# A change to a kernel

A Trainium2 kernel in raw Bass. Each change is traced through the code before it is run; then its result is given, and at the end why.

## The inputs

From the reference program:

~~~python
kernel_name = 'mk_perceiver_d1_seqx_r4_3a2d67'
~~~

The reference program's inputs, by name, type and shape:

~~~text
x: float32 [64, 64, 256]
ctx_1024: float32 [64, 256, 256]
L0_xattn_Wq: float32 [256, 256]
L0_xattn_bq: float32 [256]
L0_xattn_Wk: float32 [256, 256]
L0_xattn_bk: float32 [256]
L0_xattn_Wv: float32 [256, 256]
L0_xattn_bv: float32 [256]
L0_xattn_Wo: float32 [256, 256]
L0_xattn_bo: float32 [256]
L0_attn_w_qkv: float32 [256, 768]
L0_attn_b_qkv: float32 [768]
L0_attn_w_out: float32 [256, 256]
L0_attn_b_out: float32 [256]
L0_ffn_w_gate: float32 [1024, 256]
L0_ffn_w_up: float32 [1024, 256]
L0_ffn_w_down: float32 [256, 1024]
~~~

## The kernel

This version passes the check below. Parts that the changes do not touch are left out, as marked.

~~~python
import concourse.bass as bass
from concourse import mybir
from collections import namedtuple
from contextlib import ExitStack
F32 = mybir.dt.float32
BF16 = mybir.dt.bfloat16
F32R = mybir.dt.float32r
ALU = mybir.AluOpType
ACT = mybir.ActivationFunctionType
AX = mybir.AxisListType
P = 128
L = 64
S = 256
D = 256
H = 16
E = D // H
KT = D // P
# ... lines 18 to 23 left out
def block_kernel(nc, x, ctx_t, wq, bq, wk, bk, wv, bv, wo, bo, w_qkv, b_qk, b_v2, w_out, b_out,
                 w_gate, w_up, w_down, ident, q_mask, q_mask4, h_mask, causal, out):
# ... lines 26 to 31 left out
    with ctx:
        def sb(name, shape, dt=F32):
            return ctx.enter_context(nc.sbuf_tensor(name, shape, dt))
        def sem(name):
            return ctx.enter_context(nc.semaphore(name))
# ... lines 37 to 39 left out
        qm_sb = sb("qm_sb", [P, 2])
# ... lines 41 to 43 left out
        minus_half = sb("minus_half", [P, 1])
# ... lines 45 to 47 left out
        nmr = sb("nmr", [P, 1])
        wq_sb = sb("wq_sb", [P, KT, D])
        wqh, wql = sb("wqh", [P, KT, D], F32R), sb("wql", [P, KT, D], F32R)
        wk_sb = sb("wk_sb", [P, KT, D])
        wv_sb = sb("wv_sb", [P, KT, D])
        wkh, wkl = sb("wkh", [P, KT, D], F32R), sb("wkl", [P, KT, D], F32R)
        wvh, wvl = sb("wvh", [P, KT, D], F32R), sb("wvl", [P, KT, D], F32R)
        wo_sb = sb("wo_sb", [P, KT, D])
        bq_sb = sb("bq_sb", [P, KT])
        bk_sb = sb("bk_sb", [P, KT])
# ... lines 58 to 73 left out
        x_sb = [sb(f"x_sb{j}", [P, D]) for j in range(2)]
# ... lines 75 to 78 left out
        x1h, x1l = sb("x1h", [P, KT, 2 * P], F32R), sb("x1l", [P, KT, 2 * P], F32R)
        qb = [sb(f"qb{m}", [P, 4, 2, L]) for m in range(KT)]
# ... lines 81 to 112 left out
        w_sum = sb("w_sum", [P, 3])
        ones = sb("ones", [P, P])
        w_mean = sb("w_mean", [P, 3])
        w_scale = sb("w_scale", [P, 3])
        amax = sb("amax", [P, 1])
        amaxc = sb("amaxc", [P, 1])
        ascale = sb("ascale", [P, 1])
        fgu = [sb(f"fgu{s}", [P, 2]) for s in range(2)]
        xq = sb("xq", [P, D])
        xqT = sb("xqT", [P, KT, P], BF16)
        hid = [probs[:, 4 * s:4 * s + 4, :].rearrange("p a b -> p (a b)") for s in range(2)]
        hmax = sb("hmax", [P, 1])
        hmaxc = sb("hmaxc", [P, 1])
        hscale = sb("hscale", [P, 1])
        fd = [sb(f"fd{s}", [P, 1]) for s in range(2)]
        hq = [sb(f"hq{s}", [P, INNER]) for s in range(2)]
        hqT = sb("hqT", [P, IT, P], BF16)
        y_sb = [sb(f"y_sb{s}", [P, D]) for s in range(2)]
# ... lines 131 to 136 stand in the diff
        w3_in = [sem(f"w3_in{i}") for i in range(3)]
        const_set = sem("const_set")
# ... lines 139 to 145 stand in the diff
                (bv2_sb[:], on_all(b_v2)), (wout_sb[:], k_of(w_out)),
                (bout_sb[:], on_all(b_out)), (qm4_sb[:], q_mask4),
                (ca_sb[:], causal)]
        SET3 = [(w_raw[0].rearrange("p (k n) -> p k n", k=KT), k_of(w_gate)),
                (w_raw[1].rearrange("p (k n) -> p k n", k=KT), k_of(w_up)),
                (w_raw[2].rearrange("p (k n) -> p k n", k=IT), k_of(w_down))]
        x_in = [sem(f"x_in{j}") for j in range(2)]
        c_in = [sem(f"c_in{s}") for s in range(2)]
        stats = sem("stats")
        rstd_done = sem("rstd_done")
        xn_done = sem("xn_done")
        xb_done = sem("xb_done")
        xt_mm = sem("xt_mm")
        xt_ev = sem("xt_ev")
# ... lines 160 to 165 stand in the diff
        k_mm = sem("k_mm")
        k_ev = sem("k_ev")
        wh_split = sem("wh_split")
        wl_split = sem("wl_split")
        v_mm = sem("v_mm")
        v_ev = sem("v_ev")
        s_mm = sem("s_mm")
        max_done = sem("max_done")
        exp_done = sem("exp_done")
        inv_done = sem("inv_done")
        rm_done = sem("rm_done")
        r_mm = sem("r_mm")
        r_ev = sem("r_ev")
        t_mm = sem("t_mm")
        pt_dve = sem("pt_dve")
        pt_act = sem("pt_act")
        pv_mm = sem("pv_mm")
        op_done = sem("op_done")
        o_ev = sem("o_ev")
        y_mm = sem("y_mm")
        y_ev = sem("y_ev")
        kp, vp, op, mp = bank[0], bank[1], bank[2], bank[3]
        sp = bank[4:8]
        k_ps = kp.rearrange("p (m s) -> p m s", m=KT)
        v_ps = vp.rearrange("p (m s) -> p m s", m=2)
        o_ps = op[:, 0:KT * P].rearrange("p (m h q) -> p m h q", m=KT, h=2)
        r_ps = op[:, D:2 * D].rearrange("p (k t) -> p k t", k=KT)
# ... lines 193 to 199 stand in the diff
        def pt_count(t, s, g):
            if (s, g) in ((0, 0), (0, 2), (1, 0)):
                return pt_dve, t * 3 + ((0, 0), (0, 2), (1, 0)).index((s, g)) + 1
            return pt_act, t * 5 + ((0, 1), (0, 3), (1, 1), (1, 2), (1, 3)).index((s, g)) + 1
        def pe_xt(pe, t, to):
            pe.wait_ge(xn_done, t + 1)
            if not isinstance(t, int) or t > 2:
                pe.wait_ge(y_ev, t - 2)
# ... lines 208 to 213 stand in the diff
                cols = slice(m * P, (m + 1) * P)
                for i, (w, x) in enumerate(((wqh, x1h), (wqh, x1l), (wql, x1h))):
                    for k in range(KT):
                        last = nc.tensor.matmul(q_ps[:, m, :], w[:, k, cols], x[:, k, :],
                                                start=i + k == 0, stop=i == 2 and k == KT - 1)
            last.then_inc(q_mm, 1)
        def pe_k(pe, t, s):
            b = t * 2 + s
            pe.wait_ge(ch_done, b + 1)
            pe.wait_ge(cl_done, b + 1)
            pe.wait_ge(k_ev, b)
            for m in range(KT):
                cols = slice(m * P, (m + 1) * P)
                for n, (w, c) in enumerate(((wkh, ch), (wkh, cl), (wkl, ch))):
                    for k in range(KT):
                        last = nc.tensor.matmul(k_ps[:, m, :], w[:, k, cols], c[s][:, k, :],
                                                start=n + k == 0, stop=n == 2 and k == KT - 1)
            last.then_inc(k_mm, 1)
        def pe_v(pe, t, s, halves=(0, 1)):
            b = t * 2 + s
            if 0 in halves:
                pe.wait_ge(ch_done, b + 1)
                pe.wait_ge(cl_done, b + 1)
                pe.wait_ge(v_ev, b)
            for kh in halves:
                keys = slice(kh * P, (kh + 1) * P)
                for n, (c, w) in enumerate(((ch, wvh), (ch, wvl), (cl, wvh))):
                    for k in range(KT):
                        last = nc.tensor.matmul(v_ps[:, kh, :], c[s][:, k, keys], w[:, k, :],
                                                start=n + k == 0, stop=n == 2 and k == KT - 1)
            if 1 in halves:
                last.then_inc(v_mm, 1)
        def pe_scores(pe, t, s, n, j):
# ... lines 247 to 253 stand in the diff
                        pe.wait_ge(moved, count)
                    rows = slice(32 * c, 32 * c + 32)
                    last = nc.tensor.matmul(sp[c][:, m * S:(m + 1) * S],
                                            qb[m][rows, 2 * j + s, :, :].rearrange("p h q -> p (h q)"),
                                            k_sb[rows, m, :], start=True, stop=True)
                    if m == KT - 1:
                        last.then_inc(s_mm, 1)
        def pe_transpose(pe, t, s, groups=range(4)):
            b = t * 2 + s
            for g in groups:
                pe.wait_ge(exp_done, b * 8 + 2 * g + 2)
                for u in range(2):
                    for kh in range(2):
                        c = (2 * u + kh) * P
                        last = nc.tensor.transpose(sp[g][:, c:c + P],
                                                   probs[:, 2 * g + u, kh * P:(kh + 1) * P], id_sb[:])
                last.then_inc(t_mm, 1)
# ... lines 271 to 276 left out
        def pe_pv(pe, t, s, ahead2=True):
            b = t * 2 + s
            if s == 0 and ahead2:
                pe.wait_ge(x1h_done, t + 3)
# ... lines 281 to 301 left out
        def dve_stats(v, ln, t, src, arrived=None):
            dve_mean(v, ln, t, src, arrived)
            dve_vare(v, ln, t)
        def dve_mean(v, ln, t, src, arrived=None):
# ... lines 306 to 308 left out
            v.wait_ge(ln.xn_done, t)
            nc.vector.bn_stats(stat[:], src).then_inc(ln.stats, 1)
            v.drain()
            nc.vector.bn_aggr(mv[:], stat[:]).then_inc(ln.stats, 1)
        def dve_vare(v, ln, t):
            v.wait_ge(ln.stats, t * 3 + 2)
            v.wait_ge(ln.rstd_done, t)
            nc.vector.tensor_scalar(vare[:], mv[:, 1:2], EPS, None, ALU.add).then_inc(ln.stats, 1)
        def dve_xn(v, ln, t, src, free, per_tile=1):
            v.wait_ge(ln.rstd_done, t + 1)
            v.wait_ge(free, t * per_tile)
            nc.vector.tensor_scalar(xn[:], src, mv[:, 0:1], rstd[:, 0:1],
                                    ALU.subtract, ALU.mult).then_inc(ln.xn_done, 1)
        def dve_v(v, t, s):
            v.wait_ge(v_mm, t * 2 + s + 1)
            nc.vector.tensor_tensor(v_sb[s][:], v_ps, bv_sb[:].unsqueeze(1).to_broadcast([P, 2, D]),
                                    ALU.add).then_inc(v_ev, 1)
        def dve_k(v, t, s):
# ... lines 327 to 332 stand in the diff
            for m in range(KT):
                for h in range(2):
                    nc.vector.tensor_scalar(
                        qb[m][:, :, h, :], q_ps[:, m, :].rearrange("p (a q) -> p a q", a=4),
                        bq_sb[:, m:m + 1], qm_sb[:, h:h + 1], ALU.add,
                        ALU.mult).then_inc(qb_done, 1)
        def dve_pt(v, t, s, groups):
            b = t * 2 + s
            for g in groups:
                v.wait_ge(t_mm, b * 4 + g + 1)
                nc.vector.tensor_copy(probsT[:, 2 * g:2 * g + 2, :, :].rearrange("p a b c -> p (a b c)"),
                                      sp[g]).then_inc(pt_dve, 1)
        def dve_inverse(v, t, s):
            b = t * 2 + s
            v.wait_ge(exp_done, b * 8 + 8)
            v.wait_ge(rm_done, b)
            nc.vector.reciprocal(rinv[:], rsum[:]).then_inc(inv_done, 1)
        def dve_o(v, t, s):
# ... lines 351 to 353 left out
            v.wait_ge(o_ev, b)
            nc.vector.tensor_tensor(o_prod[:], o_ps, r_sb[:], ALU.mult).then_inc(op_done, 1)
            v.wait_ge(op_done, b + 1)
            nc.vector.tensor_tensor(oT[:, :, s * L:(s + 1) * L], o_prod[:, :, 0, :],
                                    o_prod[:, :, 1, :], ALU.add).then_inc(o_ev, 1)
        def dve_y(v, t):
            v.wait_ge(y_mm, t + 1)
            v.wait_ge(xb_done, t + 1)
            r = x_all[:, bass.ds(t, 1), :].rearrange("p a d -> p (a d)")
            nc.vector.tensor_tensor(r, y_ps, r, ALU.add).then_inc(y_ev, 1)
        def dve_max(v, t, s):
            b = t * 2 + s
            for g in range(4):
                v.wait_ge(s_mm, b * 4 + g + 1)
                nc.vector.tensor_reduce(nmax[:, 2 * g:2 * g + 2],
                                        sp[g].rearrange("p (u s) -> p u s", u=2), AX.X, ALU.max,
                                        negate=True).then_inc(max_done, 1)
        def act_xt(a, t, n, j, turned):
            a.wait_ge(xt_mm, t + 1)
            a.wait_ge(x1l_done, t)
            nc.scalar.activation(xnT[:], turned, ACT.Copy).then_inc(xt_ev, 1)
            a.wait_ge(q_mm, n)
            nc.scalar.activation(x1h[:, :, j * P:(j + 1) * P], turned, ACT.Copy).then_inc(x1h_done, 1)
        def act_c(a, t, s):
            a.wait_ge(c_in[s], (t + 1) * 16)
            if not isinstance(t, int) or t > 0:
                a.wait_ge(v_mm, t * 2 + s - 1)
                a.wait_ge(k_mm, t * 2 + s - 1)
            nc.scalar.activation(ch[s][:], c_sb[s][:], ACT.Copy).then_inc(ch_done, 1)
        def act_pt(a, t, s):
            b = t * 2 + s
            for g in ((1, 3), (1, 2, 3))[s]:
                a.wait_ge(t_mm, b * 4 + g + 1)
                nc.scalar.activation(probsT[:, 2 * g:2 * g + 2, :, :].rearrange("p a b c -> p (a b c)"),
                                     sp[g], ACT.Copy).then_inc(pt_act, 1)
        def act_r(a, t, s):
            b = t * 2 + s
            a.wait_ge(r_mm, b + 1)
            a.wait_ge(op_done, b)
            nc.scalar.activation(r_sb[:].rearrange("p m h q -> p m (h q)"), r_ps,
                                 ACT.Copy).then_inc(r_ev, 1)
        def act_exp(a, t, s, before=None, groups=range(4)):
            b = t * 2 + s
            a.wait_ge(inv_done, b)
            for g in groups:
# ... lines 399 to 401 left out
                for u in range(2):
                    j = 2 * g + u
                    nc.scalar.activation(probs[:, j, :], sp[g][:, u * S:(u + 1) * S], ACT.Exp,
                                         bias=nmax[:, j:j + 1],
                                         accum_out=rsum[:, j:j + 1]).then_inc(exp_done, 1)
        def pool_rstd(p, ln, t):
            p.wait_ge(ln.stats, t * 3 + 3)
            p.wait_ge(ln.xn_done, t)
            nc.gpsimd.tensor_tensor(rstd[:], vare[:], minus_half[:], ALU.pow).then_inc(ln.rstd_done, 1)
        def pool_xl1(p, t, j):
            p.wait_ge(xt_ev, t + 1)
            p.wait_ge(x1h_done, t + 1)
            cols = slice(j * P, (j + 1) * P)
            nc.gpsimd.tensor_tensor(x1l[:, :, cols], xnT[:], x1h[:, :, cols].bitcast(F32),
                                    ALU.subtract).then_inc(x1l_done, 1)
        def pool_xb(p, t, n, j):
            p.wait_ge(x_in[j], (n + 1) * 16)
            nc.gpsimd.tensor_tensor(x_all[:, bass.ds(t, 1), :].rearrange("p a d -> p (a d)"),
                                    x_sb[j][:], bo_sb[:], ALU.add).then_inc(xb_done, 1)
        def pool_c(p, t, s):
            p.wait_ge(ch_done, t * 2 + s + 1)
            nc.gpsimd.tensor_tensor(cl[s][:], c_sb[s][:], ch[s][:].bitcast(F32),
                                    ALU.subtract).then_inc(cl_done, 1)
        def pool_rm(p, t, s):
# ... lines 426 to 428 left out
            nc.gpsimd.tensor_tensor(rm[:].rearrange("p m (c e) -> p m c e", c=4),
# ... lines 430 to 433 left out
                                    ALU.mult).then_inc(rm_done, 1)
# ... lines 435 to 445 left out
        def pe_wsum(pe, t):
            pe.wait_ge(const_set, 2)
            pe.wait_ge(wabs_done, 12)
            pe.wait_ge(o_ev, t * 2 + 1)
            nc.tensor.matmul(ws_ps, ones[:], w_abs[:], start=True, stop=True).then_inc(wsum_mm, 1)
        def dve_wscale(v):
            v.wait_ge(wsum_mm, 1)
            nc.vector.tensor_reduce(w_sum[:], ws_ps.rearrange("p (i a) -> p i a", i=3), AX.X,
                                    ALU.add).then_inc(wscale, 1)
            v.wait_ge(wscale, 1)
            nc.vector.tensor_scalar(w_mean[:], w_sum[:], 1.0 / (D * INNER), EPS, ALU.mult,
# ... lines 457 to 459 left out
        def dve_wround(v, i):
            v.wait_ge(wscale, 3)
            w = w_all[:, i, :]
            nc.vector.tensor_scalar(w, w, w_scale[:, i // 4:i // 4 + 1], ROUND, ALU.mult,
                                    ALU.add).then_inc(wq_step, 1)
# ... lines 465 to 469 left out
        def dve_wcast(v, i):
            v.wait_ge(wq_step, 3 * i + 2)
            nc.vector.tensor_scalar(wb_all[:, i, :], w_all[:, i, :], -ROUND, None,
                                    ALU.add).then_inc(wq_step, 1)
        def act_w2h(a, i):
            a.wait_ge(w2_in, 16 * len(SET2))
            nc.scalar.activation(w2h_p[:, i, :], wqkv_p[:, i, :], ACT.Copy).then_inc(w2h_split, 1)
        def pool_w2l(p, i):
            p.wait_ge(w2h_split, i + 1)
            nc.gpsimd.tensor_tensor(w2l_p[:, i, :], wqkv_p[:, i, :], w2h_p[:, i, :].bitcast(F32),
                                    ALU.subtract).then_inc(w2l_split, 1)
# ... lines 481 to 531 left out
        def pe_project2(pe, s, col, done):
            for m in range(KT):
                cols = slice(col + m * P, col + (m + 1) * P)
                for n, (w, x) in enumerate(((w2h, xh), (w2h, xl), (w2l, xh))):
                    for k in range(KT):
                        last = nc.tensor.matmul(qk_ps[:, m, :], w[:, k, cols], x[s][:, k, :],
# ... lines 538 to 546 left out
        def pe_v2(pe, t, s, j):
            pe.wait_ge(xl_done, t + 1)
            pe.wait_ge(v2b_done, t)
            rows = slice(j * P, (j + 1) * P)
            for n, (x, w) in enumerate(((xh, w2h), (xh, w2l), (xl, w2h))):
# ... lines 552 to 555 left out
        def pe_scores2(pe, t, n, s, j):
# ... lines 557 to 563 left out
            for m in range(KT):
                for r in range(2):
                    for i in range(2):
                        q = slice(j * P + i * L, j * P + (i + 1) * L)
# ... lines 568 to 613 left out
        def dve_sub2(v, t):
            v.wait_ge(max2_done, t + 1)
            v.wait_ge(t2_mm, t * 2)
            nc.vector.tensor_tensor(sc[:], both, nmax2[:].unsqueeze(2).to_broadcast([P, 16, L]),
                                    ALU.subtract).then_inc(sub_done, 1)
        def dve_sum2(v, t):
            v.wait_ge(exp2_done, t + 1)
            nc.vector.tensor_reduce(rsum2[:], sc[:], AX.X, ALU.add).then_inc(sum2_done, 1)
# ... lines 622 to 626 left out
        def dve_o2(v, t):
# ... lines 628 to 630 left out
            nc.vector.tensor_tensor(oT2[:], o2_ps, r2_sb, ALU.mult).then_inc(o2_ev, 1)
        def dve_y2(v, t):
            v.wait_ge(y2_mm, t + 1)
            v.wait_ge(xb2_done, t + 1)
            nc.vector.tensor_tensor(at(t), y2_ps, at(t), ALU.add).then_inc(y2_ev, 1)
        def dve_v2(v, t, par):
            v.wait_ge(v2_mm, t + 1)
            if not isinstance(t, int) or t > 1:
                v.wait_ge(v2_ev, t * 4 - 4)
            nc.vector.tensor_tensor(v2b[par][:], v2_ps, bv2_sb[:], ALU.add).then_inc(v2b_done, 1)
        def act_xt2(a, t, s, j, turned):
            a.wait_ge(xt2_mm, t + 1)
            a.wait_ge(xl_done, t)
            nc.scalar.activation(xnT[:], turned, ACT.Copy).then_inc(xt2_ev, 1)
            if not isinstance(t, int) or t > 3:
                a.wait_ge(v2_mm, t - 2 - j)
            nc.scalar.activation(xh[s][:, :, j * P:(j + 1) * P], turned,
                                 ACT.Copy).then_inc(xh_done, 1)
        def act_k2(a, n, s):
            a.wait_ge(kk_mm, n + 1)
            if not isinstance(n, int) or n > 1:
# ... lines 652 to 655 left out
        def act_q2(a, n, s):
            a.wait_ge(qq_mm, n + 1)
            if not isinstance(n, int) or n > 1:
# ... lines 659 to 662 left out
        def act_v2(a, t, par):
            a.wait_ge(v2b_done, t + 1)
            a.wait_ge(pv2_mm, t)
            for i in range(2):
                for hh in range(2):
                    nc.scalar.activation(
                        v2[half(hh), i, :].rearrange("p (j h e) -> p j h e", h=2, e=E)[:, :, hh, :],
                        v2b[par][half(i), :].rearrange("p (j h e) -> p j h e", h=2, e=E)[:, :, hh, :],
                        ACT.Copy).then_inc(v2_ev, 1)
        def act_r2(a, t):
            a.wait_ge(r2_mm, t + 1)
            a.wait_ge(o2_ev, t)
            nc.scalar.activation(r2_sb, r2_ps, ACT.Copy).then_inc(r2_ev, 1)
        def act_exp2(a, t):
            a.wait_ge(sub_done, t + 1)
            nc.scalar.activation(sc[:].rearrange("p a b -> p (a b)"),
                                 sc[:].rearrange("p a b -> p (a b)"), ACT.Exp).then_inc(exp2_done, 1)
        def act_pt2(a, t):
            for m in range(KT):
                a.wait_ge(t2_mm, t * 2 + m + 1)
                nc.scalar.activation(p2T[:, 4 * m:4 * m + 4, :].rearrange("p a b -> p (a b)"),
                                     pt_ps[m], ACT.Copy).then_inc(pt2_ev, 1)
        def pool_xl(p, t, s, j):
            p.wait_ge(xt2_ev, t + 1)
            p.wait_ge(xh_done, t + 1)
            cols = slice(j * P, (j + 1) * P)
            nc.gpsimd.tensor_tensor(xl[s][:, :, cols], xnT[:], xh[s][:, :, cols].bitcast(F32),
                                    ALU.subtract).then_inc(xl_done, 1)
        def pool_kbd4(p, t, n, s, j):
            p.wait_ge(kk_ev, n * 2 + 2)
            if not isinstance(t, int) or t > 1:
                p.wait_ge(s2_mm, t - 1)
            nc.gpsimd.tensor_tensor(
                kbd4[j][:], kT2[s][:, :, j * P:(j + 1) * P].unsqueeze(2).to_broadcast([P, KT, 4, P]),
                qm4_sb[:].unsqueeze(1).unsqueeze(3).to_broadcast([P, KT, 4, P]),
                ALU.mult).then_inc(kbd4_pool, 1)
        def pool_rm2(p, t):
            p.wait_ge(inv2_done, t + 1)
            p.wait_ge(r2_mm, t)
            nc.gpsimd.tensor_tensor(rm[:].rearrange("p m (h e) -> p (m h) e", e=E),
                                    rinv2[:].unsqueeze(2).to_broadcast([P, H, E]),
                                    ones[:, 0:E].unsqueeze(1).to_broadcast([P, H, E]),
                                    ALU.mult).then_inc(rm2_done, 1)
        def pool_xb2(p, t):
            p.wait_ge(xn2_done, t + 1)
            nc.gpsimd.tensor_tensor(at(t), at(t), bout_sb[:], ALU.add).then_inc(xb2_done, 1)
# ... lines 709 to 740 left out
        def dve_scale_x(v, t):
            v.wait_ge(aq, t * 3 + 1)
            v.wait_ge(fgu_done, t)
            nc.vector.tensor_scalar(amaxc[:], amax[:], EPS, 1.0 / 127.0, ALU.max,
                                    ALU.mult).then_inc(aq, 1)
# ... lines 746 to 748 left out
        def dve_hid(v, t, par):
# ... lines 750 to 752 left out
            nc.vector.scalar_tensor_tensor(hid[par], u_both, fgu[par][:, 1:2], hid[par], ALU.mult,
                                           ALU.mult).then_inc(hid_done, 1)
# ... lines 755 to 758 left out
        def dve_unit_h(v, t):
            v.wait_ge(hqs, t * 3 + 1)
            v.wait_ge(fd_done, t)
            nc.vector.tensor_scalar(hmaxc[:], hmax[:], EPS, 1.0 / 127.0, ALU.max,
                                    ALU.mult).then_inc(hqs, 1)
# ... lines 764 to 767 left out
        def act_down(a, t, par):
# ... lines 769 to 771 left out
            nc.scalar.activation(y_sb[par][:], d_ps, ACT.Copy, scale=fd[par][:, 0:1]).then_inc(dn_done, 1)
        def pool_fin(p, t, par):
            p.wait_ge(dn_done, t + 1)
            nc.gpsimd.tensor_tensor(y_sb[par][:], y_sb[par][:], at(t), ALU.add).then_inc(fin_done, 1)
        def pool_rstd3(p, t):
            p.wait_ge(stats3, t * 3 + 2)
            p.wait_ge(rstd3_done, t)
            nc.gpsimd.tensor_tensor(vare[:], mv[:, 1:2], eps_col[:], ALU.add).then_inc(stats3, 1)
            pool_rstd(p, LN3, t)
        def pool_shift3(p, t):
            p.wait_ge(xn3_done, t)
            p.wait_ge(stats3, t * 3 + 2)
            nc.gpsimd.tensor_tensor(nmean[:], mv[:, 0:1], minus_one[:], ALU.mult)\
# ... lines 785 to 788 left out
            nc.gpsimd.tensor_tensor(nmr[:], nmean[:], rstd[:], ALU.mult).then_inc(nmr_done, 1)
        def act_xn3(a, t):
# ... lines 791 to 793 left out
            nc.scalar.activation(xn[:], at(t), ACT.Identity, bias=nmr[:, 0:1],
                                 scale=rstd[:, 0:1]).then_inc(xn3_done, 1)
        def pool_fgu(p, t, par):
            p.wait_ge(aq, t * 3 + 2)
            if not isinstance(t, int) or t > 1:
                p.wait_ge(hid_done, t - 1)
            nc.gpsimd.tensor_tensor(fgu[par][:], w_mean[:, 0:2], amaxc[:].to_broadcast([P, 2]),
                                    ALU.mult).then_inc(fgu_done, 1)
        def pool_fd_h(p, t, par):
            p.wait_ge(hqs, t * 3 + 3)
            if not isinstance(t, int) or t > 1:
                p.wait_ge(dn_done, t - 1)
                p.wait_ge(ht_mm, t * 2 - 2)
            nc.gpsimd.tensor_tensor(fd[par][:], hmaxc[:], w_mean[:, 2:3],
                                    ALU.mult).then_inc(fd_done, 1)
            nc.gpsimd.tensor_scalar(hq[par][:], hid[par], hscale[:, 0:1], ROUND, ALU.mult,
                                    ALU.add).then_inc(hs_done, 1)
        def act_scale_x(a, t):
            a.wait_ge(aq, t * 3 + 3)
            a.wait_ge(xqt_mm, t)
            nc.scalar.activation(xq[:], xn[:], ACT.Copy, bias=ROUND,
                                 scale=ascale[:, 0:1]).then_inc(xs_done, 1)
        def act_xqt(a, t):
            a.wait_ge(xqt_mm, t + 1)
            a.wait_ge(up_mm, t * 2)
            nc.scalar.activation(xqT[:], xqt_ps, ACT.Copy, bias=-ROUND).then_inc(xqt_ev, 1)
        def act_silu_half(a, t, par, n):
            half = slice(n * 512, (n + 1) * 512)
# ... lines 822 to 824 left out
        def act_silu(a, t, par):
            a.wait_ge(fgu_done, t + 1)
            if not isinstance(t, int) or t > 1:
# ... lines 828 to 830 left out
        def act_ht(a, t):
            for n in range(2):
                a.wait_ge(ht_mm, t * 2 + n + 1)
                a.wait_ge(down_mm, t)
                nc.scalar.activation(hqT[:, 4 * n:4 * n + 4, :].rearrange("p a b -> p (a b)"),
                                     h_ps[n], ACT.Copy, bias=-ROUND).then_inc(ht_ev, 1)
# ... lines 837 to 842 left out
        def pe_gate(pe, t, n):
            pe.wait_ge(xqt_ev, t + 1)
            if not isinstance(t, int) or t > 0:
# ... lines 846 to 850 left out
        def pe_up(pe, t):
            if not isinstance(t, int) or t > 0:
# ... lines 853 to 866 left out
                for c in range(4):
                    f = (4 * n + c) * P
                    last = nc.tensor.transpose(h_ps[n][:, c * P:(c + 1) * P], hq[par][:, f:f + P],
                                               id_sb[:])
                last.then_inc(ht_mm, 1)
        def pe_down(pe, t):
            pe.wait_ge(dn_done, t)
            if isinstance(t, int) and t == 0:
                pe.wait_ge(y2_ev, NT)
                pe.wait_ge(xh_done, NT)
            for k in range(IT):
                if k % 4 == 0:
                    pe.wait_ge(ht_ev, t * 2 + k // 4 + 1)
                last = nc.tensor.matmul(d_ps, hqT[:, k, :], wd_b[:, k, :],
                                        start=k == 0, stop=k == IT - 1)
            last.then_inc(down_mm, 1)
        with nc.Block() as block:
            @block.sync
# ... lines 885 to 890 stand in the diff
                for dst, src in SET1:
                    sp_.dma_start(dst, src).then_inc(w1_in, 16)
                def body(t, j, ahead2=True):
                    if ahead2:
                        sp_.wait_ge(xn_done, t + 1)
                        sp_.wait_ge(xb_done, t + 1)
                        sp_.dma_start(x_sb[j][:], x_v[bass.ds(t + 2, 1)].rearrange(
                            "a p d -> (a p) d")).then_inc(x_in[j], 16)
                    for s in range(2):
                        sp_.wait_ge(ch_done, t * 2 + s + 1)
                        sp_.wait_ge(cl_done, t * 2 + s + 1)
                        sp_.dma_start(c_sb[s][:], c_v[bass.ds(t + 1, 1), s].rearrange(
                            "a p k s -> (a p) k s")).then_inc(c_in[s], 16)
                body(0, 0)
                for dst, src in SET2:
                    sp_.dma_start(dst, src).then_inc(w2_in, 16)
                for i, (dst, src) in enumerate(SET3):
                    body(1 + i, (1 + i) % 2)
                    sp_.dma_start(dst, src).then_inc(w3_in[i], 16)
                with sp_.Fori(2, NT // 2 - 1) as n:
                    body(n * 2, 0)
                    body(n * 2 + 1, 1)
                body(NT - 2, 0, ahead2=False)
                with sp_.Fori(0, NT // 2) as n:
                    for par in range(2):
                        sp_.wait_ge(fin_done, n * 2 + par + 1)
                        sp_.dma_start(out_v[bass.ds(n * 2 + par, 1)].rearrange("a p d -> (a p) d"),
                                      y_sb[par][:]).then_inc(out_done[par], 16)
                for par in range(2):
# ... lines 920 to 935 stand in the diff
                    pe_transpose(pe, t, 0)
                    if not first:
                        pe_out(pe, t - 1)
                    pe_v(pe, t, 1, (1,))
                    if ahead2:
# ... lines 941 to 946 stand in the diff
                    pe_k(pe, t + 1, 0)
                    pe_v(pe, t + 1, 0, (0,))
                    pe_transpose(pe, t, 1)
                    if wsum:
                        pe_wsum(pe, t)
                    pe_v(pe, t + 1, 0, (1,))
                    pe_scores(pe, t + 1, 0, n + j, 1 - j)
                    if wsum:
                        pe.wait_ge(wscale, 1)
                    pe_pv(pe, t, 1)
                    pe_r(pe, t, 1)
                body(0, 0, 0, first=True)
                pe.wait_ge(w1_in, 16 * len(SET1))
                body(1, 0, 1)
                with pe.Fori(1, 4) as n:
                    body(n * 2, n, 0)
                    body(n * 2 + 1, n, 1)
                body(8, 4, 0, wsum=True)
# ... lines 965 to 971 left out
                pe_v(pe, t, 1, (0,))
                pe_transpose(pe, t, 0)
                pe_out(pe, t - 1)
                pe_v(pe, t, 1, (1,))
                pe.wait_ge(k_ev, 2 * NT)
                pe_xt2(pe, 0, x0_ps)
                pe_scores(pe, t, 1, NT // 2 - 1, 1)
# ... lines 979 to 982 left out
                pe.wait_ge(qb_done, 2 * NT)
# ... lines 984 to 1003 left out
                def body2(t, n, i, first=False, ahead5=True, project=True, ahead2=True, ahead1=True):
# ... lines 1005 to 1017 left out
                    if not first:
# ... lines 1019 to 1021 left out
                    if ahead5:
                        if not first:
# ... lines 1024 to 1026 left out
                for t in range(4):
                    body2(t, t // 2, t, first=t == 0)
# ... lines 1029 to 1061 left out
                        pe_xq(pe, t + 2)
                    pe_ht(pe, t, par)
                    if ahead2:
                        pe_gate_up(pe, t + 2)
                    pe_down(pe, t)
                body(0, 0)
                body(1, 1)
                with pe.Fori(1, NT // 2 - 1) as n:
                    body(n * 2, 0)
                    body(n * 2 + 1, 1)
                body(NT - 2, 0, ahead2=False)
                body(NT - 1, 1, ahead2=False)
            @block.vector
            def _(v):
                nc.vector.memset(minus_half[:], -0.5).then_inc(const_set, 1)
                nc.vector.memset(ones[:], 1.0).then_inc(const_set, 1)
                nc.vector.memset(v2[:], 0.0).then_inc(const_set, 1)
                nc.vector.memset(eps_col[:], EPS).then_inc(const_set, 1)
# ... lines 1080 to 1100 stand in the diff
                    if ahead2:
                        dve_stats(v, LN1, t + 2, x_sb[j][:], (x_in[j], (n + 2) * 16))
                    dve_k(v, t, 1)
                    dve_inverse(v, t, 0)
                    dve_pt(v, t, 0, (0,))
                    if ahead2:
                        dve_xn(v, LN1, t + 2, x_sb[j][:], xt_mm)
                    if not first:
                        dve_y(v, t - 1)
                    dve_pt(v, t, 0, (2,))
                    if piece is not None:
# ... lines 1112 to 1117 stand in the diff
                        dve_wclip(v, piece)
                    dve_o(v, t, 0)
                    dve_inverse(v, t, 1)
                    dve_pt(v, t, 1, (0,))
                    if scale:
                        dve_wscale(v)
                    if piece is not None:
                        dve_wcast(v, piece)
                    dve_k(v, t + 1, 0)
                    dve_v(v, t + 1, 0)
                    dve_max(v, t + 1, 0)
                body(0, 0, 0, first=True)
                body(1, 0, 1)
                with v.Fori(1, 4) as n:
                    body(n * 2, n, 0)
                    body(n * 2 + 1, n, 1)
                body(8, 4, 0, scale=True)
                for i in range(12):
# ... lines 1136 to 1145 left out
                dve_stats(v, LN2, 0, at(0))
                dve_k(v, t, 1)
# ... lines 1148 to 1151 left out
                dve_stats(v, LN2, 1, at(1))
# ... lines 1153 to 1155 left out
                dve_max(v, t, 1)
                dve_stats(v, LN2, 2, at(2))
# ... lines 1158 to 1160 left out
                nc.vector.tensor_tensor(id2_b[:], id_sb[:, 0:L].unsqueeze(1).to_broadcast([P, 2, L]),
                                        id_sb[:, L:P].unsqueeze(1).to_broadcast([P, 2, L]),
                                        ALU.add).then_inc(b_set, 1)
# ... lines 1164 to 1166 left out
                dve_stats(v, LN2, 3, at(3))
# ... lines 1168 to 1172 left out
                dve_stats(v, LN2, 4, at(4))
# ... lines 1174 to 1178 left out
                dve_stats(v, LN2, 5, at(5))
                dve_sum2(v, 0)
                dve_xn(v, LN2, 5, at(5), xt2_mm)
                def body2(t):
# ... lines 1183 to 1187 left out
                    if t + 6 < NT:
                        dve_stats(v, LN2, t + 6, at(t + 6))
# ... lines 1190 to 1210 left out
                def body(t, par):
                    if t == 1:
                        dve_y2(v, NT - 1)
                    dve_hmax(v, t, par)
                    dve_unit_h(v, t)
                    dve_scale_h(v, t)
                    if t + 2 < NT:
                        dve_absmax_x(v, t + 2)
                        dve_scale_x(v, t + 2)
                    if t + 3 < NT:
                        dve_mean(v, LN3, t + 3, at(t + 3))
                    if t == 0:
                        dve_o2(v, NT - 1)
                    if t + 1 < NT:
                        dve_hid(v, t + 1, 1 - par)
                for t in range(NT):
                    body(t, t % 2)
            @block.scalar
# ... lines 1229 to 1244 stand in the diff
                def body(t, n, j, pieces=None, w2=None, ahead2=True):
                    act_pt(a, t, 0)
                    if ahead2:
                        act_xt(a, t + 2, n + 1, j, xt_ps)
                    act_c(a, t + 1, 0)
                    if pieces:
                        act_wabs(a, pieces[0])
                    if w2 is not None:
                        act_w2h(a, w2)
                    act_exp(a, t, 1, (t, 0))
                    act_pt(a, t, 1)
                    act_c(a, t + 1, 1)
                    if pieces:
                        act_wabs(a, pieces[1])
                    act_exp(a, t + 1, 0, (t, 1))
                body(0, 0, 0)
                body(1, 0, 1)
                for i in range(6):
# ... lines 1263 to 1274 left out
                a.wait_ge(x1l_done, NT)
# ... lines 1276 to 1292 left out
                a.wait_ge(const_set, 3)
# ... lines 1294 to 1326 left out
                    if 0 < t < NT - 1:
                        act_xqt(a, t + 1)
                    if t > 0:
                        act_ht(a, t - 1)
                    if t + 2 < NT:
                        act_xn3(a, t + 2)
                    if t + 1 < NT:
                        act_silu(a, t + 1, 1 - par)
                    if t + 2 < NT:
                        act_scale_x(a, t + 2)
                    if t > 0:
                        act_down(a, t - 1, 1 - par)
                for t in range(NT):
                    body(t, t % 2)
                act_ht(a, NT - 1)
                act_down(a, NT - 1, 1)
            @block.gpsimd
            def _(p):
# ... lines 1345 to 1352 stand in the diff
                for j in range(2):
                    pool_xb(p, j, 0, j)
                def body(t, n, j, w2=None, ahead2=True):
                    if ahead2:
                        pool_rstd(p, LN1, t + 2)
                    pool_rm(p, t, 0)
                    if ahead2:
                        pool_xb(p, t + 2, n + 1, j)
                    if j == 0:
                        pool_c(p, t + 1, 0)
                    if ahead2:
                        pool_xl1(p, t + 2, j)
                    if j == 1:
                        pool_c(p, t + 1, 0)
                    pool_rm(p, t, 1)
                    pool_c(p, t + 1, 1)
                    if w2 is not None:
                        pool_w2l(p, w2)
# ... lines 1371 to 1437 left out
_NAMES = ["x", "ctx_t", "wq", "bq", "wk", "bk", "wv", "bv", "wo", "bo", "w_qkv", "b_qk", "b_v2", "w_out",
          "b_out", "w_gate", "w_up", "w_down", "ident", "q_mask", "q_mask4", "h_mask", "causal"]
def kernel(**inputs):
# ... lines 1441 to 1445 left out
    q_mask = (((p // E) % 2)[:, None] == np.arange(2)) * np.float32(E ** -0.5)
# ... lines 1447 to 1451 left out
    laid = [a["x"], a["ctx_1024"].transpose(0, 2, 1), a["L0_xattn_Wq"].T, per_partition(a["L0_xattn_bq"]),
# ... lines 1453 to 1456 left out
            a["L0_ffn_w_down"].T, np.eye(P, dtype=np.float32), q_mask.astype(np.float32),
# ... lines 1458 to 1470 left out
~~~

## The check

Each version is built for the chip and then run in the instruction-level simulator with its race detector on. The run must end, and the outputs must be finite and agree with the reference within bounds. A version can fail by a data race, a semaphore race, a deadlock, NaN or inf, wrong values, a read of memory that it has not written, or a refusal by the build. The simulator fills memory that was never written with NaN and refuses most reads of bytes that still belong to an earlier tile. The race detector takes semaphore waits and drains, with what follows from them, as order. Queue order serves between TensorE's matmuls and transposes, except in the row-tile case below; on another engine it does not order a compute instruction's write after an earlier compute instruction's read, whatever the distance. It also counts as data races, when nothing orders them, two engines on one PSUM bank and 32-partition quadrant, reads included; two matmuls from different row tiles of one tiling mode into one bank and quadrant; and two Pool instructions in which different Q7 cores both read or both write the same 16 partitions, the cores being counted from each operand's start partition. A wait on an engine's compute instruction covers its earlier compute instructions. Most reads of SBUF or PSUM bytes last written under another tensor's name are refused, padding included.

## Change 1, to the kernel above

~~~diff
--- before.py
+++ after.py
@@ -131,6 +131,7 @@
         id_in = sem("id_in")
         wq_in = sem("wq_in")
         wk_in = sem("wk_in")
+        b_in = sem("b_in")
         wv_in = sem("wv_in")
         w1_in = sem("w1_in")
         w2_in = sem("w2_in")
@@ -139,7 +140,7 @@
         def on_all(b):
             return b.rearrange("(a n) -> a n", a=1).to_broadcast([P, D])
         k_of = lambda w: w.rearrange("(k p) o -> p k o", p=P)
-        SET_Q = [(wq_sb[:], k_of(wq)), (bq_sb[:], bq), (bk_sb[:], bk), (qm_sb[:], q_mask)]
+        SET_B = [(bk_sb[:], bk), (bq_sb[:], bq), (qm_sb[:], q_mask)]
         SET1 = [(bv_sb[:], on_all(bv)), (bo_sb[:], on_all(bo)), (hm_sb[:], h_mask),
                 (wo_sb[:], k_of(wo))]
         SET2 = [(wqkv_sb[:], k_of(w_qkv)), (bqk_sb[:], b_qk),
@@ -160,6 +161,8 @@
         x1h_done = sem("x1h_done")
         x1l_done = sem("x1l_done")
         q_mm = sem("q_mm")
+        q0_mm = sem("q0_mm")
+        qb0_done = sem("qb0_done")
         qb_done = sem("qb_done")
         ch_done = sem("ch_done")
         cl_done = sem("cl_done")
@@ -193,7 +196,7 @@
         q_ps = mp.rearrange("p (m t) -> p m t", m=KT)
         y_ps = op[:, D:2 * D]
         xt_ps = op[:, D:2 * D].rearrange("p (k t) -> p k t", k=KT)
-        xt1_ps = mp[:, 0:D].rearrange("p (k t) -> p k t", k=KT)
+        xt1_ps = op[:, 0:D].rearrange("p (k t) -> p k t", k=KT)
         half = lambda hb: slice(64 * hb, 64 * hb + 64)
         rows = lambda g: half(g % 2)
         LN1 = Norm(stats, rstd_done, xn_done)
@@ -208,6 +211,17 @@
             for k in range(KT):
                 last = nc.tensor.transpose(to[:, k, :], xn[:, k * P:(k + 1) * P], id_sb[:])
             last.then_inc(xt_mm, 1)
+        def pe_q0(pe, j):
+            pe.wait_ge(x1l_done, j + 1)
+            pe.wait_ge(qb0_done, j * 4)
+            at_t = slice(j * P, (j + 1) * P)
+            for m in range(KT):
+                cols = slice(m * P, (m + 1) * P)
+                for i, (w, x) in enumerate(((wqh, x1h), (wqh, x1l), (wql, x1h))):
+                    for k in range(KT):
+                        last = nc.tensor.matmul(q_ps[:, m, at_t], w[:, k, cols], x[:, k, at_t],
+                                                start=i + k == 0, stop=i == 2 and k == KT - 1)
+            last.then_inc((q0_mm, q_mm)[j], 1)
         def pe_q(pe, n):
             pe.wait_ge(x1l_done, n * 2 + 2)
             for m in range(KT):
@@ -247,7 +261,10 @@
             b = t * 2 + s
             pe.wait_ge(k_ev, b + 1)
             for m in range(KT):
-                pe.wait_ge(qb_done, n * 4 + 2 * m + 2)
+                if isinstance(t, int) and t == 0:
+                    pe.wait_ge(qb0_done, 2 * m + 2)
+                else:
+                    pe.wait_ge(qb_done, n * 4 + 2 * m + 2)
                 for c in range(4):
                     if m == 0 and (not isinstance(b, int) or b > 0):
                         moved, count = pt_count(t + s - 1, 1 - s, c)
@@ -327,6 +344,16 @@
             v.wait_ge(k_mm, t * 2 + s + 1)
             nc.vector.tensor_tensor(k_sb[:], k_ps, bk_sb[:].unsqueeze(2).to_broadcast([P, KT, S]),
                                     ALU.add).then_inc(k_ev, 1)
+        def dve_q0(v, j):
+            v.wait_ge((q0_mm, q_mm)[j], 1)
+            at_t = slice(j * P, (j + 1) * P)
+            for m in range(KT):
+                for h in range(2):
+                    nc.vector.tensor_scalar(
+                        qb[m][:, 2 * j:2 * j + 2, h, :],
+                        q_ps[:, m, at_t].rearrange("p (a q) -> p a q", a=2),
+                        bq_sb[:, m:m + 1], qm_sb[:, h:h + 1], ALU.add,
+                        ALU.mult).then_inc((qb0_done, qb_done)[j], 1)
         def dve_q(v, n):
             v.wait_ge(q_mm, n + 1)
             v.wait_ge(s_mm, n * 16)
@@ -885,6 +912,7 @@
             def _(sp_):
                 sp_.dma_start(x_sb[0][:], x_v[0]).then_inc(x_in[0], 16)
                 sp_.dma_start(c_sb[0][:], c_v[0, 0]).then_inc(c_in[0], 16)
+                sp_.dma_start(wq_sb[:], k_of(wq)).then_inc(wq_in, 16)
                 sp_.dma_start(x_sb[1][:], x_v[1]).then_inc(x_in[1], 16)
                 sp_.dma_start(wv_sb[:], k_of(wv)).then_inc(wv_in, 16)
                 sp_.dma_start(c_sb[1][:], c_v[0, 1]).then_inc(c_in[1], 16)
@@ -920,16 +948,22 @@
                     sp_.wait_ge(out_done[par], 16 * (NT // 2))
             @block.tensor
             def _(pe):
+                pe.wait_ge(const_set, 2)
+                for i in range(8):
+                    nc.tensor.matmul(sp[0][:, 0:P], ones[:], ones[:], start=True, stop=True)
                 pe.wait_ge(id_in, 16)
                 pe_xt(pe, 0, xt_ps)
+                for i in range(4):
+                    nc.tensor.matmul(sp[0][:, 0:P], ones[:], ones[:], start=True, stop=True)
                 pe.wait_ge(wl_split, 1)
                 pe_k(pe, 0, 0)
+                pe.wait_ge(wl_split, 2)
+                pe_q0(pe, 0)
+                pe_scores(pe, 0, 0, 0, 0)
+                pe.wait_ge(wl_split, 3)
+                pe_v(pe, 0, 0)
+                pe.wait_ge(x1h_done, 1)
                 pe_xt(pe, 1, xt1_ps)
-                pe.wait_ge(wl_split, 2)
-                pe_v(pe, 0, 0)
-                pe.wait_ge(wl_split, 3)
-                pe_q(pe, 0)
-                pe_scores(pe, 0, 0, 0, 0)
                 def body(t, n, j, first=False, wsum=False, ahead2=True):
                     pe_k(pe, t, 1)
                     pe_v(pe, t, 1, (0,))
@@ -941,6 +975,8 @@
                         pe_xt(pe, t + 2, xt_ps)
                     pe_scores(pe, t, 1, n, j)
                     pe_pv(pe, t, 0, ahead2)
+                    if first:
+                        pe_q0(pe, 1)
                     if j == 1:
                         pe_q(pe, n + 1)
                     pe_r(pe, t, 0)
@@ -1080,21 +1116,23 @@
                 nc.vector.memset(minus_one[:], -1.0).then_inc(const_set, 1)
                 dve_stats(v, LN1, 0, x_sb[0][:], (x_in[0], 16))
                 dve_xn(v, LN1, 0, x_sb[0][:], xt_mm)
-                dve_stats(v, LN1, 1, x_sb[1][:], (x_in[1], 16))
                 v.wait_ge(wh_split, 1)
                 nc.vector.tensor_tensor(wkl[:], wk_sb[:], wkh[:].bitcast(F32),
                                         ALU.subtract).then_inc(wl_split, 1)
+                v.wait_ge(wh_split, 2)
+                nc.vector.tensor_tensor(wql[:], wq_sb[:], wqh[:].bitcast(F32),
+                                        ALU.subtract).then_inc(wl_split, 1)
+                v.wait_ge(b_in, 16 * len(SET_B))
+                dve_k(v, 0, 0)
+                dve_stats(v, LN1, 1, x_sb[1][:], (x_in[1], 16))
+                dve_q0(v, 0)
                 dve_xn(v, LN1, 1, x_sb[1][:], xt_mm)
-                for n, (w, h, l) in enumerate(((wv_sb, wvh, wvl), (wq_sb, wqh, wql))):
-                    v.wait_ge(wh_split, n + 2)
-                    nc.vector.tensor_tensor(l[:], w[:], h[:].bitcast(F32),
-                                            ALU.subtract).then_inc(wl_split, 1)
-                v.wait_ge(wq_in, 16 * len(SET_Q))
-                dve_k(v, 0, 0)
+                v.wait_ge(wh_split, 3)
+                nc.vector.tensor_tensor(wvl[:], wv_sb[:], wvh[:].bitcast(F32),
+                                        ALU.subtract).then_inc(wl_split, 1)
+                dve_max(v, 0, 0)
                 v.wait_ge(w1_in, 16 * len(SET1))
                 dve_v(v, 0, 0)
-                dve_q(v, 0)
-                dve_max(v, 0, 0)
                 def body(t, n, j, first=False, scale=False, piece=None, ahead2=True):
                     if not first:
                         dve_o(v, t - 1, 1)
@@ -1112,6 +1150,8 @@
                         dve_wround(v, piece)
                     dve_v(v, t, 1)
                     dve_max(v, t, 1)
+                    if first:
+                        dve_q0(v, 1)
                     if j == 1:
                         dve_q(v, n + 1)
                     if piece is not None:
@@ -1229,16 +1269,18 @@
             def _(a):
                 a.dma_start(id_sb[:], ident).then_inc(id_in, 16)
                 a.dma_start(wk_sb[:], k_of(wk)).then_inc(wk_in, 16)
-                for dst, src in SET_Q:
-                    a.dma_start(dst, src).then_inc(wq_in, 16)
+                for dst, src in SET_B:
+                    a.dma_start(dst, src).then_inc(b_in, 16)
+                a.wait_ge(const_set, 1)
+                nc.scalar.activation(nmr[:], minus_half[:], ACT.Exp)
                 act_c(a, 0, 0)
                 a.wait_ge(wk_in, 16)
                 nc.scalar.activation(wkh[:], wk_sb[:], ACT.Copy).then_inc(wh_split, 1)
                 act_xt(a, 0, 0, 0, xt_ps)
+                a.wait_ge(wq_in, 16)
+                nc.scalar.activation(wqh[:], wq_sb[:], ACT.Copy).then_inc(wh_split, 1)
                 a.wait_ge(wv_in, 16)
                 nc.scalar.activation(wvh[:], wv_sb[:], ACT.Copy).then_inc(wh_split, 1)
-                a.wait_ge(wq_in, 16 * len(SET_Q))
-                nc.scalar.activation(wqh[:], wq_sb[:], ACT.Copy).then_inc(wh_split, 1)
                 act_xt(a, 1, 0, 1, xt1_ps)
                 act_c(a, 0, 1)
                 act_exp(a, 0, 0)
@@ -1345,8 +1387,8 @@
                 p.wait_ge(const_set, 1)
                 pool_rstd(p, LN1, 0)
                 pool_c(p, 0, 0)
+                pool_xl1(p, 0, 0)
                 pool_rstd(p, LN1, 1)
-                pool_xl1(p, 0, 0)
                 pool_xl1(p, 1, 1)
                 pool_c(p, 0, 1)
                 p.wait_ge(w1_in, 16 * len(SET1))
~~~

### Trace

1. The hunks in order:
 - New semaphore `b_in`. `SET_Q` becomes `SET_B` (bk, bq, qm), and wq is loaded apart on `wq_in`.
 - New semaphores `q0_mm` and `qb0_done`.
 - `xt1_ps` moves from bank 3 (`mp`) to bank 2 (`op[:, 0:D]`).
 - New `pe_q0(j)` computes half of q into bank 3 columns `at_t`. j=0 increments `q0_mm`, j=1 increments `q_mm`.
 - `pe_scores` for t=0 waits on `qb0_done`.
 - New `dve_q0(j)` writes `qb[m][:, 2j:2j+2]`.
 - SP loads wq third.
 - PE preamble: 8 + 4 warm-up matmuls into `sp[0]`, a new order, and `pe_q0(0)` in place of `pe_q(0)`.
 - PE body: `pe_q0(1)` after `pe_pv(t, 0)` when `first`.
 - DVE preamble is reordered, and the body gains `dve_q0(1)`.
 - ACT: `SET_B` loads, a warm-up Exp into `nmr`, wqh split before wvh.
 - Pool: `pool_xl1(0,0)` goes ahead of `pool_rstd(1)`.

2. `b_in`: three DMAs of 16 give 48, and DVE waits `16 * len(SET_B)` = 48 before `dve_k(0,0)`, hence before `dve_q0(0)` reads bq_sb and qm_sb. `wq_in` now gets only 16, and ACT waits 16 before reading wq_sb. DVE reads wq_sb after `wh_split` >= 2, which is ACT's wqh copy, itself after that wait. The split order is wk, wq, wv on ACT, with DVE's `wl_split` in the same order. PE waits 1 before `pe_k`, 2 before `pe_q0`, and 3 before `pe_v`. The indices agree.

3. Warm-ups on PE: `ones` is written by DVE's second memset, and `const_set` >= 2 covers it. Do the writes to `sp[0]` race with the scores? `pe_scores(0,0)` waits `k_ev` 1. DVE gives that after `k_mm` 1, and a wait on an engine's compute instruction covers its earlier compute instructions, all twelve warm-ups included. Nobody reads the warm-up sums, and the scores use start=True.

4. Warm-up Exp on ACT: `minus_half` is written before `const_set` 1. `nmr` is next written by Pool in the feed-forward part, after Pool waits on many later ACT results. `act_exp2` likewise passes no bias to Exp, so the operand form is one the kernel already builds.

5. Bank 2 sharing: may `pe_xt(1, xt1_ps)` run while ACT reads `xt_ps`? The Trainium skill's PSUM page makes two engines on one bank and quadrant a collision whatever the columns. The added `pe.wait_ge(x1h_done, 1)` comes after both ACT reads of `turned` in `act_xt(0)`, so it closes that pair. For the next writer, `pe_xt(2)` in body(0), `pe_transpose(0,0)` has already waited on `exp_done`, and `act_exp(0,0)` follows `act_xt(1)` on ACT. The bank is free by then.

6. Preamble progress: `pe_q0(0)` waits `x1l_done` 1, from `pool_xl1(0,0)`, which needs `xt_ev` 1 and `x1h_done` 1 from `act_xt(0)`. That call needs `xt_mm` 1 and `q_mm` 0, both met. DVE's `dve_stats` 1, `dve_q0(0)` and `dve_xn(1)` follow. `dve_xn(1)` needs `rstd_done` 2, and Pool's `pool_rstd(1)` precedes any need of tile 1's transpose. `pe_scores(0,0)` waits `qb0_done` 2 and 4, both from `dve_q0(0)`. Next `pe_v(0,0)`, then `pe_xt(1)` with `xn_done` 2. `act_xt(1, 0, 1)` waits `q_mm` >= 0 and brings `x1h_done` to 2. The preamble finishes.

7. Values in the halves: `pe_q0(0)` writes bank 3 columns 0:128 and 256:384, and `rearrange(a=2)` gives [P, 2, 64], matching `qb[m][:, 0:2, h, :]`. The groups are opened and finished one after another, so a later start's bit clearing harms no open group. Before `pe_q0(1)` writes columns 128:256 and 384:512 it waits `qb0_done` 4, so DVE has finished reading bank 3.

8. The removed `pe_q(0)` also took its increment with it: it used to raise `q_mm` to 1 before body(0). Who waits for `q_mm` 1 now? In ACT's body(0, 0, 0), `act_xt(a, t + 2, n + 1, j, xt_ps)` is `act_xt(2, 1, 0)`. It evacuates into xnT, then executes `a.wait_ge(q_mm, n)` with n = 1, and only afterwards does the x1h copy raise `x1h_done` from 2 to 3. The wait protects x1h columns 0:128 from being overwritten before q has read them.

9. Where does `q_mm` reach 1? `pe_q0(0)` increments `(q0_mm, q_mm)[0]`, which is `q0_mm`. Only `pe_q0(1)` raises `q_mm` to 1, and in PE's body(0) the order is `pe_xt(2)`, `pe_scores(0,1)`, `pe_pv(pe, t, 0, ahead2)`, then `if first: pe_q0(pe, 1)`.

10. Does PE get past `pe_pv(0, 0, True)`? It starts with `if s == 0 and ahead2: pe.wait_ge(x1h_done, t + 3)`, which is `x1h_done` >= 3. body(0, 0, 0, first=True) leaves `ahead2=True`, so the wait is emitted. `x1h_done` is raised once per `act_xt`: 1 for tile 0, 2 for tile 1, 3 for tile 2. So PE waits for tile 2's x1h copy, ACT holds that copy until `q_mm` is 1, and that increment sits behind PE's wait on the same queue.

11. Could another increment break the cycle? The printed `q_mm` increments are `pe_q0(1)` and `pe_q`. The first `pe_q` is in body(1), behind the same wait. `act_xt` is the only printed place that raises `x1h_done`, and its third call is the blocked one. DVE goes on to `dve_q0(1)`, which waits `q_mm` 1 as well, and Pool stops at `pool_xl1(2)`, waiting `x1h_done` 3. The cycle depends on no timing.

12. Remaining places: `qb_done` reaches 4 from `dve_q0(1)`, so the later counts `n * 4 + ...` would agree. `pe_q(1)` would be ordered behind `dve_q0(1)`'s bank 3 reads by `pe_scores(1,0)`'s `qb_done` waits. No earlier race or uninitialised read showed up in the preamble.

13. Weighing: the only fault found is the cycle of steps 8 to 11, between PE's `x1h_done` >= 3 in `pe_pv(0,0)` and ACT's `q_mm` >= 1 in `act_xt(2, 1, 0)`. It is met in the first body on every schedule. The forecast is that the run stops with PE and ACT waiting on each other.

Verdict before the run: it deadlocks (chance of passing: 3 in 100).

### Result

The version deadlocked.

~~~text
DeadlockException: Deadlock detected!
simulate(): machine quiescent with 11 timeline(s) still parked — deadlock:
  Core 0: ACT waits for PE, PE waits for ACT.
  The program has branches, so an instruction said to be still to come may never run.
  Core 0: ACT is stuck at I-7671 (Activation, kernel.py:403): q_mm (Sem123) is 0 and must be >= 1. PE I-393 (Matmult, kernel.py:222) would add 1, but comes 30 instructions after I-362, where PE is stuck; 4 more instructions would add to it.
  Core 0: PE is stuck at I-362 (EventSemaphore, just before kernel.py:308): x1h_done (Sem121) is 2 and must be >= 3. ACT I-7671 (Activation, kernel.py:403) would add 1, but ACT is stuck at it; 15 more instructions would add to it.
  Core 0: SP is stuck at I-82 (EventSemaphore, just before kernel.py:930): ch_done (Sem127) is 2 and must be >= 3. ACT I-7675 (Activation, kernel.py:409) would add 1, but comes 2 instructions after I-7671, where ACT is stuck; 33 more instructions would add to it.
  Core 0: PL is stuck at I-10449 (TensorTensor, kernel.py:450): ch_done (Sem12
~~~

## Trying a fix

Steps 8 to 11 found this cycle. ACT stands at I-7671 with `q_mm` (Sem123) 0 of 1, PE at I-362 with `x1h_done` (Sem121) 2 of 3, and PE's increment I-393 comes 30 instructions after I-362. The repair must issue `pe_q0(pe, 1)` ahead of the wait in `pe_pv`.

~~~diff
--- before.py
+++ after.py
@@ -975,7 +975,7 @@
                         pe_xt(pe, t + 2, xt_ps)
                     pe_scores(pe, t, 1, n, j)
-                    pe_pv(pe, t, 0, ahead2)
                     if first:
                         pe_q0(pe, 1)
+                    pe_pv(pe, t, 0, ahead2)
                     if j == 1:
                         pe_q(pe, n + 1)
~~~

`pe_q0(1)` needs `x1l_done` 2 and `qb0_done` 4, both supplied by the preamble. It raises `q_mm` to 1, ACT then raises `x1h_done` to 3, and `pe_pv` proceeds. It writes bank 3, whose earlier DVE reads `qb0_done` 4 covers, and both halves of q precede ACT's overwrite of x1h. The counts stay unchanged. The remaining risk is a race in the reordered start or in left-out lines, hidden so far by the deadlock. Chance of passing: 87 in 100.

The patched version passed the check.

The run confirms that the reordered start passes, with no race behind the deadlock; the patched version was not run on a chip. The patch cures the fault and keeps the split. "The repair must issue `pe_q0(pe, 1)` ahead" is too strong: by the code, for tile 2 ACT could instead wait `q0_mm` 1 in `act_xt`, since that copy overwrites x1h columns 0:128, which `pe_q0(0)` reads and `pe_q0(1)` does not. With the patch, tile 2's x1h copy and `pe_pv(0,0)` both follow the second half.

## Why change 1 failed

The deciding rule, from the order of each engine's queue in the code: a wait cannot be met by an increment queued behind a wait that depends on it. In the passing kernel `pe_q(pe, 0)` raised `q_mm` before the body, so ACT's wait was met by then. A chip would hang as well (not run): the Trainium skill's page on debugging hangs names unsatisfiable semaphore waits as a cause.

The trace in hindsight. The forecast was right, and steps 8 to 10 decided it.

Step 11 has one false detail: "Pool stops at `pool_xl1(2)`, waiting `x1h_done` 3". With j = 0, Pool's body runs `pool_c(p, t + 1, 0)` before `pool_xl1`, so it stops at `pool_c(1, 0)`, which waits `ch_done` 3. The message's PL line names `ch_done`. Pool is only a bystander, so the cycle stands.

The same step's claim that DVE stops at `dve_q0(1)` is not confirmed: the message is cut before any DVE line. The preamble did run through, as step 6 expected, since PE was stuck in `pe_pv(0,0)`. The patched version passed, so step 12's finding of no earlier race or uninitialised read held in the run as well.

To carry over. When a producer is split into an early and a late half and the old semaphore moves to the late half, check every remaining wait on it for a consumer whose own progress the producing queue awaits before the late half.
